# A change to a kernel

A Trainium2 kernel in Tile for eight cores. Each change is traced through the code before it is run; then its result is given, and at the end why.

## The inputs

From the reference program:

~~~python
kernel_name = 'mk_early_fusion_d1_tok_img768_r4_19c204'
~~~

The reference program's inputs, by name, type and shape, before any split over the cores:

~~~text
x: bfloat16 [16, 3, 96, 96]
txt: bfloat16 [16, 77, 192]
L0_tok_proj_w: bfloat16 [192, 768]
L0_tok_proj_b: bfloat16 [192]
L0_attn_w_qkv: bfloat16 [192, 576]
L0_attn_b_qkv: bfloat16 [576]
L0_attn_scale: bfloat16 [12]
L0_attn_w_proj: bfloat16 [192, 192]
L0_attn_b_proj: bfloat16 [192]
L0_ffn_posembed: bfloat16 [16, 192]
L0_ffn_pos_w: bfloat16 [192, 192]
L0_ffn_pos_b: bfloat16 [192]
L0_ffn_gate_w: bfloat16 [192, 192]
L0_ffn_gate_b: bfloat16 [192]
L0_ffn_eg_w: bfloat16 [16, 96, 192]
L0_ffn_eu_w: bfloat16 [16, 96, 192]
L0_ffn_ed_w: bfloat16 [16, 192, 192]
L0_ffn_sg_w: bfloat16 [192, 384]
L0_ffn_su_w: bfloat16 [192, 384]
L0_ffn_sd_w: bfloat16 [384, 192]
L0_ffn_ln_g: bfloat16 [192]
L0_ffn_ln_b: bfloat16 [192]
L0_ffn_m1_w: bfloat16 [192, 192]
L0_ffn_m1_b: bfloat16 [192]
L0_ffn_m2_w: bfloat16 [192, 192]
L0_ffn_m2_b: bfloat16 [192]
~~~

## The kernel

This version passes the check below. Parts that the changes do not touch are left out, as marked.

~~~python
import concourse.bass as bass
from concourse import mybir
A = mybir.AluOpType
F = mybir.ActivationFunctionType
X = mybir.AxisListType.X
f32 = mybir.dt.float32
bf = mybir.dt.bfloat16
h16 = mybir.dt.float16
i32 = mybir.dt.int32
PSUM = bass.MemoryType.PSUM
# ... lines 11 to 19 stand in the diff
    steps = []
    p = 1
    while p < n:
        k = p
        while k >= 1:
            comps = []
            for j in range(k % p, n - k, 2 * k):
                for i in range(k):
                    a, b = i + j, i + j + k
                    g = a // (2 * p)
                    if g == b // (2 * p) and b < real and g * 2 * p + p < real:
                        comps.append((a, b))
            steps.append((k, comps))
            k //= 2
        p *= 2
    need = set(range(keep))
    out = []
    for k, c in reversed(steps):
        cc = [(a, b, a in need, b in need) for a, b in c if a in need or b in need]
        for a, b, _, _ in cc:
            need |= {a, b}
# ... lines 41 to 43 left out
def patterns(idx):
    idx = sorted(idx)
    runs = []
    for x in idx:
        if runs and runs[-1][0] + runs[-1][1] == x:
            runs[-1][1] += 1
        else:
            runs.append([x, 1])
    res = []
    i = 0
    while i < len(runs):
        s, l = runs[i]
        st, c = 0, 1
        if i + 1 < len(runs) and runs[i + 1][1] == l:
            st = runs[i + 1][0] - s
            c = 2
            while i + c < len(runs) and runs[i + c][1] == l and runs[i + c][0] - runs[i + c - 1][0] == st:
                c += 1
        res.append([s, st, c, l])
        i += c
    out = []
    i = 0
    while i < len(res):
        s, st, c, l = res[i]
        m, big = 1, 0
        while i + m < len(res) and res[i + m][1:] == [st, c, l] and (m == 1 or res[i + m][0] - res[i + m - 1][0] == big):
            if m == 1:
                big = res[i + 1][0] - s
            m += 1
        out.append((s, big, m, st, c, l))
        i += m
    return out
def wire_ap(base, pat, shift, T):
    s, big, m, st, c, l = pat
    dims = [list(base.ap[0])]
    if m > 1:
        dims.append([big * T, m])
    if c > 1:
        dims.append([st * T, c])
    dims.append([1, l * T])
    return bass.AP(tensor=base.tensor, offset=base.offset + (s + shift) * T, ap=dims)
def lin_ap(base, pat, start, T):
    s, big, m, st, c, l = pat
    dims = [list(base.ap[0])]
    if m > 1:
        dims.append([c * l * T, m])
    if c > 1:
        dims.append([l * T, c])
    dims.append([1, l * T])
# ... lines 93 to 98 stand in the diff
    ins = {k: v[tuple(slice(None) for _ in v.shape)] for k, v in ins.items()}
    V, S, G, PE = nc.vector, nc.scalar, nc.gpsimd, nc.tensor
    g = lambda n: ins["L0_ffn_" + n]
    at = lambda n: ins["L0_attn_" + n]
    out = outs[0][:, :, :]
    es = contextlib.ExitStack()
    with es:
        es.enter_context(nc.allow_low_precision(reason="fp16 activations"))
        cp = es.enter_context(tc.tile_pool(name="const", bufs=1))
        wk = es.enter_context(tc.tile_pool(name="work", bufs=2))
        def kload(name, ap, nf, bias=None, eng=nc.sync):
            t = cp.tile([97 if bias is not None else 96, 2, nf], bf, name=name)
            eng.dma_start(out=t[0:96], in_=ap.rearrange("(c k) n -> k c n", k=96))
            if bias is not None:
                eng.dma_start(out=t[96:97, 1, :], in_=bias.unsqueeze(0))
            return t
        xim = [cp.tile([48, 6, 96], bf, name=f"xim{b}") for b in range(2)]
        txt = [cp.tile([77, 192], bf, name=f"txt{b}") for b in range(2)]
        pw = cp.tile([96, 2, 768], bf, name="pw")
        nc.sync.dma_start(out=pw[:], in_=ins["L0_tok_proj_w"].rearrange("(c e) k -> e c k", e=96))
        for b in range(2):
# ... lines 120 to 131 left out
        gw = kload("gw", g("gate_w"), 192)
        gb = cp.tile([1, 192], bf, name="gb")
        nc.sync.dma_start(out=gb[:], in_=g("gate_b").unsqueeze(0))
        wp = kload("wp", at("w_proj"), 192, at("b_proj"))
        big = cp.tile([128, 384], bf, name="big")
        G.memset(big[:], 0.0)
        G.affine_select(out=big[:, :], in_=big[:, :], compare_op=A.not_equal, fill=1.0, base=128, pattern=[[-1, 384]], channel_multiplier=1)
        ident = big[:, 128:256]
        id96 = big[0:96, 128:224]
        shiftm = big[0:77, 128 - 36:128 - 36 + NT]
        idh = cp.tile([128, 128], h16, name="idh")
        G.tensor_copy(out=idh[:], in_=ident)
        nidh = cp.tile([128, 128], h16, name="nidh")
        G.tensor_scalar(out=nidh[:], in0=ident, scalar1=-1.0, scalar2=1.0, op0=A.mult, op1=A.mult)
        id4 = cp.tile([NT, 4, NT], bf, name="id4")
        G.tensor_copy(out=id4[:], in_=big[0:NT, 128:128 + NT].unsqueeze(1).broadcast_to([NT, 4, NT]))
        maskd = cp.tile([NT, NT], bf, name="maskd")
        G.memset(maskd[:], 0.0)
        G.affine_select(out=maskd[:], in_=maskd[:], compare_op=A.not_equal, fill=-1e30, base=0, pattern=[[-1, NT]], channel_multiplier=1)
        G.memset(maskd[0:1, 0:1], 0.0)
        ones = cp.tile([NT, NT], h16, name="ones")
        G.memset(ones[:], 1.0)
        ind = cp.tile([1, NT], bf, name="ind")
        G.memset(ind[:], 0.0)
        G.memset(ind[:, 0:36], 1.0)
        mhalf = cp.tile([128, 1], f32, name="mhalf")
        G.memset(mhalf[:], -0.5)
        hm = cp.tile([96, 2, 6], f32, name="hm")
        G.memset(hm[:], 1.0)
        G.affine_select(out=hm[:], in_=hm[:], compare_op=A.is_ge, fill=0.0, base=0, pattern=[[0, 2], [-16, 6]], channel_multiplier=1)
        G.affine_select(out=hm[:], in_=hm[:], compare_op=A.is_ge, fill=0.0, base=15, pattern=[[0, 2], [16, 6]], channel_multiplier=-1)
        qm = cp.tile([96, 2, 6], f32, name="qm")
# ... lines 164 to 190 stand in the diff
        pwT = cp.tile([48, 16, 192], bf, name="pwT")
        for q in range(4):
            ps = PS([48, 4, 2, 96], bf, "pst")
            for k in range(4):
                for c in range(2):
                    PE.transpose(ps[:, k, c, :], pw[:, c, :].rearrange("e (k w) -> e k w", w=16)[:, :, 4 * q + k], id96)
            dst = pwT[:, 4 * q:4 * q + 4, :].rearrange("k a n -> k (a n)")
            src = ps[:].rearrange("k a c n -> k (a c n)")
            if q % 2:
                S.copy(out=dst, in_=src)
            else:
                V.tensor_copy(out=dst, in_=src)
        def gate_prep():
            pT = wk.tile([97, 2, 16], bf, name="pT")
            G.memset(pT[96:97], 1.0)
            ps = PS([96, 2, 16], bf, "psp")
            for c in range(2):
                PE.transpose(ps[:, c, :], pose[:, 96 * c:96 * c + 96], big[0:16, 128:144])
            V.tensor_copy(out=pT[0:96], in_=ps[:])
            pl = PS([16, 192], f32, "pl")
            PE.matmul(pl[:], lhsT=pT[0:96, 0, :], rhs=posw[0:96, 0, :], start=True, stop=False)
            PE.matmul(pl[:], lhsT=pT[:, 1, :], rhs=posw[:, 1, :], start=False, stop=True)
            mx = wk.tile([16, 1], f32, name="pmx")
            V.tensor_reduce(out=mx[:], in_=pl[:], axis=X, op=A.max, negate=True)
            pe = wk.tile([16, 192], f32, name="pe")
            sm = wk.tile([16, 1], f32, name="psm")
            S.activation(out=pe[:], in_=pl[:], func=F.Exp, bias=mx[:], accum_out=sm[:])
            V.reciprocal(out=sm[:], in_=sm[:])
            V.tensor_scalar_mul(out=pe[:], in0=pe[:], scalar1=sm[:])
            pst = PS([96, 2, 16], f32, "pst2")
            for c in range(2):
                PE.transpose(pst[:, c, :], pe[:, 96 * c:96 * c + 96], id32[0:16, 0:16])
# ... lines 223 to 229 stand in the diff
            V.tensor_tensor(out=p2[:], in0=peT[:], in1=peT[:], op=A.mult)
            bsq = wk.tile([1, 192], f32, name="bsq")
            bv = wk.tile([1, 1], f32, name="bv")
            S.activation(out=bsq[:], in_=gb[:], func=F.Square, accum_out=bv[:])
            pv = PS([1, 16], f32, "pv")
            for c in range(2):
                PE.matmul(pv[:], lhsT=vv[:, c:c + 1], rhs=p2[:, c, :], start=(c == 0), stop=(c == 1))
            ce = wk.tile([1, 16], f32, name="ce")
            V.tensor_scalar(out=ce[:], in0=pv[:], scalar1=bv[:], scalar2=0.81 / 192, op0=A.add, op1=A.mult)
# ... lines 239 to 252 stand in the diff
                PE.transpose(ps[:, c, 0:NT], src[:, 96 * c:96 * c + 96], idt[0:NT, 0:NT])
            return ps[:, :, 0:NT]
        def attention(b):
            hp = PS([NT, 192], f32, "hp")
            PE.matmul(hp[:], lhsT=shiftm, rhs=txt[b][:], start=True, stop=False)
            for w in range(16):
                PE.matmul(hp[0:36, :], lhsT=xim[b][:].rearrange("p n (m w) -> p n m w", w=16)[:, :, :, w], rhs=pwT[:, w, :], start=False, stop=False)
            PE.matmul(hp[:], lhsT=ind[:], rhs=pb[:], start=False, stop=True)
            h = wk.tile([NT, 192], f32, name="h")
            S.copy(out=h[:], in_=hp[:])
            xn = wk.tile([NT, 192], h16, name="xn")
            layernorm(h[:], xn[:], 1e-5)
            xt = xnT[b]
            S.copy(out=xt[0:96], in_=transpose2(xn, h16, idh))
            yield
            qk = PS([96, 4, NT], f32, "qk")
            for i in (2, 3, 0, 1):
                PE.matmul(qk[:, i, :], lhsT=wq[0:96, 0, 96 * i:96 * i + 96], rhs=xt[0:96, 0, :], start=True, stop=False)
                PE.matmul(qk[:, i, :], lhsT=wq[:, 1, 96 * i:96 * i + 96], rhs=xt[:, 1, :], start=False, stop=True)
            qks = wk.tile([96, 4, NT], h16, name="qks")
            S.copy(out=qks[:], in_=qk[:])
# ... lines 274 to 279 left out
            vp = PS([NT, 192], f32, "vp")
# ... lines 281 to 297 left out
                V.tensor_tensor(out=dg[:], in0=id4[:], in1=mneg[:, 4 * bk:4 * bk + 4].unsqueeze(2).broadcast_to([NT, 4, NT]), op=A.mult)
                dgs.append(dg)
            yield
            for bk in range(3):
                st = PS([NT, 4, NT], f32, "st")
                PE.matmul(st[:], lhsT=maskd[:], rhs=id4[:], start=True, stop=False)
                p = 0
                for c, h0, h1 in HS[bk]:
                    PE.matmul(st[:, p:p + h1 - h0, :], lhsT=qks[:, 2 + c, :], rhs=qe[:, c, h0:h1, :], start=False, stop=False)
                    p += h1 - h0
                PE.matmul(st[:], lhsT=ones[:], rhs=dgs[bk][:], start=False, stop=True)
                S.activation(out=PT[:, 4 * bk:4 * bk + 4, :], in_=st[:], func=F.Exp)
            o = PS([NT, 12, 17], f32, "o")
            for hh in range(12):
                PE.matmul(o[:, hh, :], lhsT=PT[:, hh, :], rhs=vaug[b][:, hh, :], start=True, stop=True)
            yield
            rd = wk.tile([NT, 12], f32, name="rd")
            V.reciprocal(out=rd[:], in_=o[:, :, 16])
            on = wk.tile([NT, 12, 16], h16, name="on")
            V.tensor_tensor(out=on[:], in0=o[:, :, 0:16], in1=rd[:].unsqueeze(2).broadcast_to([NT, 12, 16]), op=A.mult)
            S.copy(out=oT[b][0:96], in_=transpose2(on[:].rearrange("t h d -> t (h d)"), h16, idh))
# ... lines 319 to 340 stand in the diff
        nc.sync.dma_start(out=sdw[:], in_=g("sd_w").rearrange("(c k) n -> k c n", k=128))
        egu = cp.tile([96, 2, NE, 192], bf, name="egu")
        nc.sync.dma_start(out=egu[:, 0], in_=g("eg_w").rearrange("e k n -> k e n"))
        nc.sync.dma_start(out=egu[:, 1], in_=g("eu_w").rearrange("e k n -> k e n"))
        edw = cp.tile([96, NE, 2, 192], bf, name="edw")
        for c in range(2):
            nc.sync.dma_start(out=edw[:, :, c, :], in_=g("ed_w")[:, 96 * c:96 * c + 96, :].rearrange("e k n -> k e n"))
        m1 = kload("m1", g("m1_w"), 192)
        m2 = kload("m2", g("m2_w"), 192, g("m2_b"))
        cols = cp.tile([96, 3, 2], f32, name="cols")
        cols16 = cp.tile([96, 3, 2], bf, name="cols16")
# ... lines 352 to 557 stand in the diff
~~~

## The check

Each version is built for the chip and then run in the instruction-level simulator with its race detector on. The run must end, and the outputs must be finite and agree with the reference within bounds. A version can fail by a data race, a semaphore race, a deadlock, NaN or inf, wrong values, a read of memory that it has not written, or a refusal by the build. The simulator fills memory that was never written with NaN and refuses most reads of bytes that still belong to an earlier tile. Tile gives a tile its slot at its first write; tiles of one tag take their slots in the order in which the code first writes them, while other ready work may be reordered; a deadlock over slots is found when the kernel is built.

## Change 1, to the kernel above

~~~diff
--- before.py
+++ after.py
@@ -11,9 +11,12 @@
 NT = 113
 NE = 16
 ALL = ("core_a", "core_b", "hbm")
-STREAMS = [("P", 5), ("E", 7), ("D", 4)]
-f32r = mybir.dt.float32r
-EVEN = 96
+STREAMS = [("P", [("A", e) for e in range(0, 4)]), ("P", [("A", e) for e in range(4, 8)]), ("P", [("A", e) for e in range(8, 12)]),
+           ("E", [("A", e) for e in range(12, 16)]), ("E", [("B", e) for e in range(0, 4)]),
+           ("D", [("B", e) for e in range(4, 8)]), ("D", [("C", e) for e in range(0, 4)] + [("Z", 0)])]
+PEC = 0.83
+LAT = 100
+ETYPES = {"V": mybir.EngineType.DVE, "G": mybir.EngineType.Pool, "S": mybir.EngineType.Activation, "T": mybir.EngineType.PE}
 def input_shard_spec():
     return {"x": (ALL, None, None, None), "txt": (ALL, None, None)}
 def sort_steps(real=192, n=256, keep=96):
@@ -93,6 +96,95 @@
     return bass.AP(tensor=base.tensor, offset=base.offset + start * T, ap=dims)
 def pat_len(pat):
     return pat[2] * pat[4] * pat[5]
+class Plan:
+    def __init__(self, res):
+        self.ops = []
+        self.res = res
+    def add(self, eng, n, deps, fn, acq=None, rel=None, fixed=0):
+        c = {"V": 1.0417, "G": 2.156, "S": 0.833, "T": PEC}[eng] * n + {"V": 65, "G": 52, "S": 95, "T": 12}[eng] + fixed
+        self.ops.append((eng, c, [d for d in deps if d is not None], fn, acq, rel))
+        return len(self.ops) - 1
+    def order(self):
+        import heapq
+        ops = self.ops
+        n = len(ops)
+        succ = [[] for _ in range(n)]
+        indeg = [0] * n
+        for i, o in enumerate(ops):
+            for d in set(o[2]):
+                succ[d].append(i)
+                indeg[i] += 1
+        cp = [0] * n
+        for i in range(n - 1, -1, -1):
+            cp[i] = ops[i][1] + LAT + max([cp[j] for j in succ[i]], default=0)
+        free_at = dict.fromkeys("VGST", 0)
+        ready = {e: [] for e in "VGST"}
+        res = dict(self.res)
+        for i in range(n):
+            if indeg[i] == 0:
+                heapq.heappush(ready[ops[i][0]], (-cp[i], i))
+        ev, seq, now, done = [], [], 0, 0
+        while done < n:
+            for e in "VGST":
+                if free_at[e] <= now and ready[e]:
+                    held, pick = [], None
+                    while ready[e]:
+                        c = heapq.heappop(ready[e])
+                        a = ops[c[1]][4]
+                        if a and res[a] == 0:
+                            held.append(c)
+                            continue
+                        pick = c[1]
+                        break
+                    for h in held:
+                        heapq.heappush(ready[e], h)
+                    if pick is not None:
+                        if ops[pick][4]:
+                            res[ops[pick][4]] -= 1
+                        free_at[e] = now + ops[pick][1]
+                        seq.append(pick)
+                        heapq.heappush(ev, (free_at[e], 0, pick))
+            assert ev, "deadlock"
+            now, kind, i = heapq.heappop(ev)
+            if kind == 0:
+                done += 1
+                if ops[i][5]:
+                    res[ops[i][5]] += 1
+                heapq.heappush(ev, (now + LAT, 1, i))
+            else:
+                for j in succ[i]:
+                    indeg[j] -= 1
+                    if indeg[j] == 0:
+                        heapq.heappush(ready[ops[j][0]], (-cp[j], j))
+        return seq
+    def emit(self):
+        for i in self.order():
+            self.ops[i][3]()
+def chunks(idx, n):
+    res = []
+    for s0, bg, m, st, c, l in patterns(idx):
+        if m * c == 1:
+            for o in range(0, l, n):
+                res.append((s0 + o, 0, 1, 0, 1, min(n, l - o)))
+            continue
+        per = max(1, n // l)
+        if m > 1 and c <= per:
+            k = max(1, per // c)
+            for o in range(0, m, k):
+                res.append((s0 + o * bg, bg, min(k, m - o), st, c, l))
+        else:
+            for i in range(m):
+                for o in range(0, c, per):
+                    res.append((s0 + i * bg + o * st, 0, 1, st, min(per, c - o), l))
+    return res
+def flat_like(t, n, dst):
+    base = t[:, 0:n]
+    dims = [list(base.ap[0])]
+    stride = n
+    for d in list(dst.shape)[1:]:
+        stride //= d
+        dims.append([stride, d])
+    return bass.AP(tensor=base.tensor, offset=base.offset, ap=dims)
 def kernel(tc, ins, outs):
     import contextlib
     nc = tc.nc
@@ -164,27 +256,30 @@
         V.tensor_tensor(out=qm[:], in0=hm[:], in1=scl[:].rearrange("p (c h) -> p c h", c=2), op=A.mult)
         id32 = cp.tile([128, 128], f32, name="id32")
         G.tensor_copy(out=id32[:], in_=ident)
-        h2 = [cp.tile([NT, 192], f32, name=f"h2_{b}") for b in range(2)]
-        zTh = [cp.tile([96, 2, NT], h16, name=f"zTh{b}") for b in range(2)]
+        zero = cp.tile([1, 384], bf, name="zero")
+        G.memset(zero[:], 0.0)
+        h2 = [cp.tile([128, 192], f32, name=f"h2_{b}") for b in range(2)]
+        zTh = cp.tile([96, 2, 226], h16, name="zTh")
+        zT = cp.tile([97, 2, 226], f32, name="zT")
         vaug = [cp.tile([NT, 12, 17], h16, name=f"vaug{b}") for b in range(2)]
         xnT = [cp.tile([97, 2, NT], h16, name=f"xnT{b}") for b in range(2)]
         oT = [cp.tile([97, 2, NT], h16, name=f"oT{b}") for b in range(2)]
-        zT = [cp.tile([97, 2, NT], f32, name=f"zT{b}") for b in range(2)]
         for b in range(2):
             G.memset(vaug[b][:], 1.0)
             G.memset(xnT[b][96:97], 1.0)
             G.memset(oT[b][96:97], 1.0)
-            G.memset(zT[b][96:97].bitcast(f32), 1.0)
+        G.memset(zT[96:97], 1.0)
         def layernorm(src, dst, eps):
-            st = wk.tile([NT, 6], f32, name="bst")
-            mv = wk.tile([NT, 2], f32, name="bmv")
-            V.bn_stats(out=st[:], in_=src)
-            V.bn_aggr(out=mv[:], in_=st[:])
-            ve = wk.tile([NT, 1], f32, name="bve")
-            V.tensor_scalar_add(out=ve[:], in0=mv[:, 1:2], scalar1=eps)
-            rs = wk.tile([NT, 1], f32, name="brs")
-            G.tensor_tensor(out=rs[:], in0=ve[:], in1=mhalf[0:NT, :], op=A.pow)
-            V.tensor_scalar(out=dst, in0=src, scalar1=mv[:, 0:1], scalar2=rs[:], op0=A.subtract, op1=A.mult)
+            R = src.shape[0]
+            st = wk.tile([128, 6], f32, name="bst")[0:R]
+            mv = wk.tile([128, 2], f32, name="bmv")[0:R]
+            V.bn_stats(out=st, in_=src)
+            V.bn_aggr(out=mv, in_=st)
+            ve = wk.tile([128, 1], f32, name="bve")[0:R]
+            V.tensor_scalar_add(out=ve, in0=mv[:, 1:2], scalar1=eps)
+            rs = wk.tile([128, 1], f32, name="brs")[0:R]
+            G.tensor_tensor(out=rs, in0=ve, in1=mhalf[0:R, :], op=A.pow)
+            V.tensor_scalar(out=dst, in0=src, scalar1=mv[:, 0:1], scalar2=rs, op0=A.subtract, op1=A.mult)
         pa_cm = tc.tile_pool(name="psA", bufs=8, space=PSUM)
         pa = pa_cm.__enter__()
         PS = lambda shape, dt, name: pa.tile(shape, dt, name=name, tag="w")
@@ -223,7 +318,7 @@
             peT = cp.tile([96, 2, 16], f32, name="peT")
             V.tensor_copy(out=peT[:], in_=pst[:])
             vv = wk.tile([96, 2], f32, name="vvs")
-            sq = wk.tile([96, 2, 192], f32, name="gsq")
+            sq = cp.tile([96, 2, 192], f32, name="gsq")
             for c in range(2):
                 S.activation(out=sq[:, c, :], in_=gw[:, c, :], func=F.Square, accum_out=vv[:, c:c + 1])
             p2 = wk.tile([96, 2, 16], f32, name="p2")
@@ -239,14 +334,14 @@
             half = wk.tile([1, 16], f32, name="half")
             G.memset(half[:], 0.5)
             G.tensor_tensor(out=ce[:], in0=ce[:], in1=half[:], op=A.pow)
-            brow = wk.tile([1, 16, 192], f32, name="brow")
+            brow = cp.tile([1, 16, 192], f32, name="brow")
             V.tensor_tensor(out=brow[:], in0=gb[:].unsqueeze(1).broadcast_to([1, 16, 192]), in1=ce[:].unsqueeze(2).broadcast_to([1, 16, 192]), op=A.subtract)
             we = cp.tile([97, 2, 16, 192], f32, name="we")
             nc.sync.dma_start(out=we[96:97, 1], in_=brow[:])
             for e in range(16):
                 for c in range(2):
                     G.tensor_scalar(out=we[0:96, c, e, :], in0=gw[:, c, :], scalar1=peT[:, c, e:e + 1], scalar2=1.0, op0=A.mult, op1=A.mult)
-            return we
+            return we, peT
         def transpose2(src, dt, idt):
             ps = PS([96, 2, 128], dt, "ptr")
             for c in range(2):
@@ -319,22 +414,21 @@
             pp = PS([NT, 192], f32, "pp")
             PE.matmul(pp[:], lhsT=oT[b][0:96, 0, :], rhs=wp[0:96, 0, :], start=True, stop=False)
             PE.matmul(pp[:], lhsT=oT[b][:, 1, :], rhs=wp[:, 1, :], start=False, stop=True)
-            V.tensor_tensor(out=h2[b][:], in0=pp[:], in1=h[:], op=A.add)
+            V.tensor_tensor(out=h2[b][0:NT], in0=pp[:], in1=h[:], op=A.add)
             yield
             z = wk.tile([NT, 192], f32, name="z")
-            layernorm(h2[b][:], z[:], 1e-5)
+            layernorm(h2[b][0:NT], z[:], 1e-5)
             tr = transpose2(z, f32, id32)
-            S.copy(out=zT[b][0:96], in_=tr)
-            V.tensor_copy(out=zTh[b][:], in_=tr)
-            yield z
+            S.copy(out=zT[0:96, :, NT * b:NT * b + NT], in_=tr)
+            V.tensor_copy(out=zTh[:, :, NT * b:NT * b + NT], in_=tr)
+            yield
         gens = [attention(0), attention(1)]
-        zs = [None, None]
-        we = None
+        we = peT = None
         for stage in range(6):
             for b in range(2):
-                zs[b] = next(gens[b])
+                next(gens[b])
             if stage == 0:
-                we = gate_prep()
+                we, peT = gate_prep()
         sgw = kload("sgw", g("sg_w"), 384)
         suw = kload("suw", g("su_w"), 384)
         sdw = cp.tile([128, 3, 192], bf, name="sdw")
@@ -352,206 +446,283 @@
         for i, n in enumerate(("ln_g", "ln_b", "m1_b")):
             nc.sync.dma_start(out=cols16[:, i, :], in_=g(n).rearrange("(c k) -> k c", k=96))
         G.tensor_copy(out=cols[:], in_=cols16[:])
+        gwf = cp.tile([97, 2, 192], f32, name="gwf")
+        G.tensor_copy(out=gwf[0:96], in_=gw[:])
+        gb32 = cp.tile([1, 192], f32, name="gb32")
+        G.tensor_copy(out=gb32[:], in_=gb[:])
+        nc.sync.dma_start(out=gwf[96:97, 1, :], in_=gb32[:])
+        h2r = [h2[0], cp.tile([128, 192], f32, name="h2B")]
+        nc.sync.dma_start(out=h2r[0][NT:128, :], in_=h2[1][0:15, :])
+        nc.sync.dma_start(out=h2r[1][0:98, :], in_=h2[1][15:NT, :])
+        xz = cp.tile([97, 2, 16, 2], f32, name="xz")
+        G.memset(xz[96:97], 1.0)
+        for c in range(2):
+            G.tensor_tensor(out=xz[0:96, c], in0=peT[:, c, :].unsqueeze(2).broadcast_to([96, 16, 2]), in1=zT[0:96, c, 224:226].unsqueeze(1).broadcast_to([96, 16, 2]), op=A.mult)
+        zrow = {k: cp.tile([128, 192], h16, name="zrow" + k) for k in "ABC"}
+        zrow["Z"] = cp.tile([32, 192], h16, name="zrowZ")
+        zz = cp.tile([96, 2, 16, 2], h16, name="zz")
+        G.tensor_copy(out=zz[:], in_=zTh[:, :, 224:226].unsqueeze(2).broadcast_to([96, 2, 16, 2]))
+        for kind in "ABCZ":
+            ps = PS([128, 192], f32, "zrp")
+            for c in range(2):
+                dst = lambda p0, p1: ps[p0:p1, 96 * c:96 * c + 96]
+                if kind == "A":
+                    PE.matmul(dst(0, 128), lhsT=zTh[:, c, 0:128], rhs=idh[0:96, 0:96], start=True, stop=True)
+                elif kind == "B":
+                    for i in range(2):
+                        PE.matmul(dst(64 * i, 64 * i + 64), lhsT=zTh[:, c, 128:192], rhs=idh[0:96, 0:96], start=True, stop=True)
+                elif kind == "C":
+                    for i in range(4):
+                        PE.matmul(dst(32 * i, 32 * i + 32), lhsT=zTh[:, c, 192:224], rhs=idh[0:96, 0:96], start=True, stop=True)
+                else:
+                    PE.matmul(dst(0, 32), lhsT=zz[:, c].rearrange("p e t -> p (e t)"), rhs=idh[0:96, 0:96], start=True, stop=True)
+            (S.copy if kind in "AC" else V.tensor_copy)(out=zrow[kind][:], in_=ps[0:32] if kind == "Z" else ps[:])
         streams = []
+        for si, (kind, colz) in enumerate(STREAMS):
+            T = len(colz)
+            D = cp.tile([128, 192, T], f32, name=f"D{si}")
+            tmp = cp.tile([128, 96, T], f32, name=f"tmp{si}") if kind != "E" else None
+            D16 = D[:].rearrange("p w t -> p (w t)").bitcast(h16).rearrange("p (w t two) -> p w t two", t=T, two=2)
+            streams.append(dict(kind=kind, T=T, cols=colz, D=D, D16=D16, tmp=tmp, i=si))
         nk = 0
-        for b in range(2):
-            e0 = 0
-            for kind, T in STREAMS:
-                si = len(streams)
-                D = cp.tile([NT, 192, T], f32, name=f"D{si}")
-                tmp = cp.tile([NT, 96, T], f32, name=f"tmp{si}") if kind != "E" else None
-                D16 = D[:].rearrange("p w t -> p (w t)").bitcast(h16).rearrange("p (w t two) -> p w t two", t=T, two=2)
-                streams.append(dict(kind=kind, T=T, b=b, e0=e0, D=D, D16=D16, tmp=tmp, i=si))
-                e0 += T
-        for j in range(len(STREAMS)):
-            for b in range(2):
-                s = streams[b * len(STREAMS) + j]
-                T, e0, D16 = s["T"], s["e0"], s["D16"]
-                G.tensor_copy(out=D16[:, :, :, 0], in_=zs[b][:].unsqueeze(2).broadcast_to([NT, 192, T]))
-                for c in range(0, T, 2):
-                    n = min(2, T - c)
-                    e = e0 + c
-                    kp = PS([NT, 2, 192], f32, "kp")
-                    PE.matmul(kp[:, 0:n, :], lhsT=zT[b][0:96, 0, :], rhs=we[0:96, 0, e:e + n, :], start=True, stop=False)
-                    PE.matmul(kp[:, 0:n, :], lhsT=zT[b][:, 1, :], rhs=we[:, 1, e:e + n, :], start=False, stop=True)
-                    dst = D16[:, :, c:c + n, 1].rearrange("p w t -> p t w")
-                    if nk % 2:
-                        V.tensor_copy(out=dst, in_=kp[:, 0:n, :])
+        for s in streams:
+            T, D16 = s["T"], s["D16"]
+            c = 0
+            while c < T:
+                kind, e = s["cols"][c]
+                n = 1
+                while c + n < T and s["cols"][c + n] == (kind, e + n):
+                    n += 1
+                if kind == "Z":
+                    G.memset(s["D"][32:128, :, c:c + n], 0.0) if False else None
+                    for p0 in (32, 64, 96):
+                        G.memset(s["D"][p0:p0 + 32, :, c:c + n], 0.0)
+                R = 32 if kind == "Z" else 128
+                G.tensor_copy(out=D16[0:R, :, c:c + n, 0], in_=zrow[kind][:].unsqueeze(2).broadcast_to([R, 192, n]))
+                for j in range(0, n, 2):
+                    m = min(2, n - j)
+                    kp = PS([128, 2, 192], f32, "kp")
+                    if kind == "Z":
+                        for k in range(2):
+                            PE.matmul(kp[0:32, 0, :], lhsT=xz[0:96 + k, k].rearrange("p e t -> p (e t)"), rhs=gwf[0:96 + k, k, :], start=(k == 0), stop=(k == 1))
                     else:
-                        S.copy(out=dst, in_=kp[:, 0:n, :])
+                        G_ = {"A": 1, "B": 2, "C": 4}[kind]
+                        W_ = 128 // G_
+                        t0 = {"A": 0, "B": 128, "C": 192}[kind]
+                        for i in range(G_):
+                            for k in range(2):
+                                ee = e + j + (16 // G_) * i
+                                PE.matmul(kp[W_ * i:W_ * i + W_, 0:m, :], lhsT=zT[0:96 + k, k, t0:t0 + W_], rhs=we[0:96 + k, k, ee:ee + m, :], start=(k == 0), stop=(k == 1))
+                    dst = D16[0:R, :, c + j:c + j + m, 1].rearrange("p w t -> p t w")
+                    (V.tensor_copy if nk % 2 else S.copy)(out=dst, in_=kp[0:R, 0:m, :])
                     nk += 1
+                c += n
         pa_cm.__exit__(None, None, None)
         pe_ = es.enter_context(tc.tile_pool(name="psE", bufs=4, space=PSUM, reuse_waits="tile"))
         yps = es.enter_context(tc.tile_pool(name="psY", bufs=1, space=PSUM, reuse_waits="tile"))
         pw_ = es.enter_context(tc.tile_pool(name="psW", bufs=3, space=PSUM, reuse_waits="tile"))
         PW = lambda shape, dt, name: pw_.tile(shape, dt, name=name, tag="w")
-        def hv(ap):
-            a = [list(d) for d in ap.ap]
-            return ap.bitcast(h16)
-        def chunk_idx(idx, n):
-            pt = patterns(idx)
-            res = []
-            for p in pt:
-                s0, bg, m, st, c, l = p
-                if l >= n:
-                    for o in range(0, l, n):
-                        assert m * c == 1 or l <= n
-                    if m * c == 1:
-                        for o in range(0, l, n):
-                            res.append([(s0 + o, 0, 1, 0, 1, min(n, l - o))])
-                        continue
-                runs = [s0 + i * bg + j * st for i in range(m) for j in range(c)]
-                per = max(1, n // l)
-                if m > 1 and c <= per:
-                    k = max(1, per // c)
-                    for o in range(0, m, k):
-                        res.append([(s0 + o * bg, bg, min(k, m - o), st, c, l)])
-                else:
-                    for i in range(m):
-                        for o in range(0, c, per):
-                            res.append([(s0 + i * bg + o * st, 0, 1, st, min(per, c - o), l)])
-            return [q for r in res for q in r]
-        def step(s, comps, k):
+        hw = es.enter_context(tc.tile_pool(name="hid", bufs=4))
+        plan = Plan({"E": 4, "W": 3, "X": 3})
+        hv = lambda ap: ap.bitcast(h16)
+        def step(s, comps, k, prev):
             T = s["T"]
             base = s["D"][:].rearrange("p w t -> p (w t)")
             both_idx = [a for a, _, x, y in comps if x and y]
             both = patterns(both_idx)
             oa = patterns([a for a, _, x, y in comps if x and not y])
             ob = patterns([a for a, _, x, y in comps if y and not x])
-            pos = 0
+            cur = []
             if s["kind"] == "E":
                 pend = []
-                for pt in chunk_idx(both_idx, 256 // T):
+                for pt in chunks(both_idx, 256 // T):
                     n = pat_len(pt) * T * 2
-                    ps = pe_.tile([NT, 512], f32, name="eps", tag="e")
-                    PE.matmul(ps[:, 0:n], lhsT=idh[0:NT, 0:NT], rhs=hv(wire_ap(base, pt, 0, T)), start=True, stop=False)
-                    PE.matmul(ps[:, 0:n], lhsT=idh[0:NT, 0:NT], rhs=hv(wire_ap(base, pt, k, T)), start=False, stop=False)
-                    pend.append((pt, n, ps))
+                    box = {}
+                    def mm1(pt=pt, n=n, box=box):
+                        box["ps"] = ps = pe_.tile([128, 512], f32, name="eps", tag="e")
+                        PE.matmul(ps[:, 0:n], lhsT=idh[:], rhs=hv(wire_ap(base, pt, 0, T)), start=True, stop=False)
+                        PE.matmul(ps[:, 0:n], lhsT=idh[:], rhs=hv(wire_ap(base, pt, k, T)), start=False, stop=False)
+                    pend.append((pt, n, box, plan.add("T", 2 * n, prev, mm1, acq="E")))
+                mids = []
                 for pt in both:
-                    a, b2 = wire_ap(base, pt, 0, T), wire_ap(base, pt, k, T)
-                    V.tensor_tensor(out=a, in0=a, in1=b2, op=A.max)
-                for pt, n, ps in pend:
-                    PE.matmul(ps[:, 0:n], lhsT=nidh[0:NT, 0:NT], rhs=hv(wire_ap(base, pt, 0, T)), start=False, stop=True)
-                    dst = hv(wire_ap(base, pt, k, T))
-                    S.copy(out=dst, in_=flat_like(ps, n, dst))
+                    def mx(pt=pt):
+                        a, b2 = wire_ap(base, pt, 0, T), wire_ap(base, pt, k, T)
+                        V.tensor_tensor(out=a, in0=a, in1=b2, op=A.max)
+                    mids.append(plan.add("V", pat_len(pt) * T, prev + [p[3] for p in pend], mx))
+                for pt, n, box, p in pend:
+                    def mm2(pt=pt, n=n, box=box):
+                        PE.matmul(box["ps"][:, 0:n], lhsT=nidh[:], rhs=hv(wire_ap(base, pt, 0, T)), start=False, stop=True)
+                    def ev(pt=pt, n=n, box=box):
+                        dst = hv(wire_ap(base, pt, k, T))
+                        S.copy(out=dst, in_=flat_like(box["ps"], n, dst))
+                    q = plan.add("T", n, mids + [p], mm2)
+                    cur.append(plan.add("S", n, [q], ev, rel="E"))
             else:
                 tb = s["tmp"][:].rearrange("p w t -> p (w t)")
+                pos = 0
                 for pt in both:
                     a, b2, t = wire_ap(base, pt, 0, T), wire_ap(base, pt, k, T), lin_ap(tb, pt, pos, T)
+                    n = pat_len(pt) * T
                     pos += pat_len(pt)
+                    mx = lambda o, a=a, b2=b2, op=A.max: V.tensor_tensor(out=o, in0=a, in1=b2, op=op)
                     if s["kind"] == "P":
-                        G.tensor_tensor(out=t.bitcast(i32), in0=a.bitcast(i32), in1=b2.bitcast(i32), op=A.add)
-                        V.tensor_tensor(out=a, in0=a, in1=b2, op=A.max)
-                        G.tensor_tensor(out=b2.bitcast(i32), in0=t.bitcast(i32), in1=a.bitcast(i32), op=A.subtract)
+                        x = plan.add("G", n, prev, lambda a=a, b2=b2, t=t: G.tensor_tensor(out=t.bitcast(i32), in0=a.bitcast(i32), in1=b2.bitcast(i32), op=A.add))
+                        y = plan.add("V", n, prev + [x], lambda mx=mx, a=a: mx(a))
+                        cur.append(plan.add("G", n, [y], lambda a=a, b2=b2, t=t: G.tensor_tensor(out=b2.bitcast(i32), in0=t.bitcast(i32), in1=a.bitcast(i32), op=A.subtract)))
                     else:
-                        V.tensor_tensor(out=t, in0=a, in1=b2, op=A.max)
-                        V.tensor_tensor(out=b2, in0=a, in1=b2, op=A.min)
-                        S.copy(out=a, in_=t)
-            for pt in oa:
-                a, b2 = wire_ap(base, pt, 0, T), wire_ap(base, pt, k, T)
-                V.tensor_tensor(out=a, in0=a, in1=b2, op=A.max)
-            for pt in ob:
-                a, b2 = wire_ap(base, pt, 0, T), wire_ap(base, pt, k, T)
-                V.tensor_tensor(out=b2, in0=a, in1=b2, op=A.min)
-        def flat_like(ps, n, dst):
-            base = ps[:, 0:n]
-            shp = list(dst.shape)[1:]
-            dims = [list(base.ap[0])]
-            stride = n
-            for d in shp:
-                stride //= d
-                dims.append([stride, d])
-            return bass.AP(tensor=base.tensor, offset=base.offset, ap=dims)
-        zero = cp.tile([1, 384], bf, name="zero")
-        G.memset(zero[:], 0.0)
-        Y = yps.tile([NT, 2, 192], f32, name="Y")
-        def ymm(b, lhsT, rhs):
-            PE.matmul(Y[:, b, :], lhsT=lhsT, rhs=rhs, start=False, stop=False, skip_group_check=True)
+                        x = plan.add("V", n, prev, lambda mx=mx, t=t: mx(t))
+                        y = plan.add("V", n, prev + [x], lambda mx=mx, b2=b2: mx(b2, op=A.min))
+                        cur += [y, plan.add("S", n, [x, y], lambda a=a, t=t: S.copy(out=a, in_=t))]
+            for pts, sh, op in ((oa, 0, A.max), (ob, k, A.min)):
+                for pt in pts:
+                    def one(pt=pt, sh=sh, op=op):
+                        V.tensor_tensor(out=wire_ap(base, pt, sh, T), in0=wire_ap(base, pt, 0, T), in1=wire_ap(base, pt, k, T), op=op)
+                    cur.append(plan.add("V", pat_len(pt) * T, prev, one))
+            return cur
+        Y = yps.tile([128, 2, 192], f32, name="Y")
+        vTA = cp.tile([96, 16, 128], bf, name="vTA")
+        vTB = cp.tile([96, 16, 98], bf, name="vTB")
+        def ymm(part, lhsT, rhs):
+            PE.matmul(Y[0:128 if part == 0 else 98, part, :], lhsT=lhsT, rhs=rhs, start=False, stop=False, skip_group_check=True)
         def yflat(start, stop):
-            PE.matmul(Y[:].rearrange("t b n -> t (b n)"), lhsT=zero[:, 0:NT], rhs=zero[:], start=start, stop=stop, skip_group_check=True)
-        def shared():
-            yflat(True, False)
-            for b in range(2):
-                sl = wk.tile([128, 3, NT], f32, name="sl")
-                hid = wk.tile([128, 3, NT], h16, name="shid")
-                gp = PW([128, 3, NT], f32, "sgp")
-                up = PW([128, 3, NT], f32, "sup")
-                for t, w in ((gp, sgw), (up, suw)):
+            PE.matmul(Y[:].rearrange("t b n -> t (b n)"), lhsT=zero[:, 0:128], rhs=zero[:], start=start, stop=stop, skip_group_check=True)
+        PARTS = ((0, 128), (128, 98))
+        yops = []
+        y0 = plan.add("T", 384, [], lambda: yflat(True, False))
+        def shared(part):
+            t0, n = PARTS[part]
+            bx = {}
+            def up_mm(key, w):
+                def f():
+                    t = bx[key] = PW([128, 3, 128], f32, "s" + key)
                     for i in range(3):
                         for c in range(2):
-                            PE.matmul(t[:, i, :], lhsT=w[:, c, 128 * i:128 * i + 128], rhs=zTh[b][:, c, :], start=(c == 0), stop=(c == 1))
-                S.activation(out=sl[:], in_=gp[:], func=F.Silu)
-                V.tensor_tensor(out=hid[:], in0=up[:], in1=sl[:], op=A.mult)
+                            PE.matmul(t[:, i, 0:n], lhsT=w[:, c, 128 * i:128 * i + 128], rhs=zTh[:, c, t0:t0 + n], start=(c == 0), stop=(c == 1))
+                return f
+            def silu():
+                bx["sl"] = hw.tile([128, 3, 128], f32, name="sl")
+                S.activation(out=bx["sl"][:, :, 0:n], in_=bx["g"][:, :, 0:n], func=F.Silu)
+            def mul():
+                bx["h"] = hw.tile([128, 3, 128], h16, name="shid")
+                V.tensor_tensor(out=bx["h"][:, :, 0:n], in0=bx["u"][:, :, 0:n], in1=bx["sl"][:, :, 0:n], op=A.mult)
+            def dn():
                 for i in range(3):
-                    ymm(b, hid[:, i, :], sdw[:, i, :])
-        def post1(s):
-            b, T, K, si = s["b"], s["T"], s["D16"], s["i"]
-            vv = wk.tile([NT, T, 96], bf, name="vv")
-            ex = wk.tile([NT, T, 96], f32, name="ex")
-            sm = wk.tile([NT, T], f32, name="sm")
-            nm = wk.tile([NT, T], f32, name="nm")
-            V.tensor_scalar_mul(out=nm[:], in0=K[:, 0, :, 1], scalar1=-1.0)
+                    ymm(part, bx["h"][:, i, 0:n], sdw[:, i, :])
+            a = plan.add("T", 6 * n, [], up_mm("g", sgw), acq="W")
+            b = plan.add("T", 6 * n, [a], up_mm("u", suw), acq="W")
+            c = plan.add("S", 3 * n, [a], silu, rel="W")
+            d = plan.add("V", 3 * n, [b, c], mul, rel="W", fixed=60)
+            yops.append(plan.add("T", 3 * 192, [d, y0], dn))
+        def post1(s, prev):
+            T, K = s["T"], s["D16"]
+            bx = {}
+            def neg():
+                for nm, sh, dt in (("vv", [128, T, 96], bf), ("ex", [128, T, 96], h16), ("sm", [128, T], f32), ("nm", [128, T], f32)):
+                    bx[nm] = cp.tile(sh, dt, name=f"{nm}{s['i']}")
+                V.tensor_scalar_mul(out=bx["nm"][:], in0=K[:, 0, :, 1], scalar1=-1.0)
+            a = plan.add("V", T, prev, neg)
+            es_ = []
             for c in range(T):
-                S.activation(out=ex[:, c, :], in_=K[:, 0:96, c, 1], func=F.Exp, bias=nm[:, c:c + 1], accum_out=sm[:, c:c + 1])
-            V.reciprocal(out=sm[:], in_=sm[:])
-            for c in range(T):
-                V.scalar_tensor_tensor(out=vv[:, c, :], in0=ex[:, c, :], scalar=sm[:, c:c + 1], in1=K[:, 0:96, c, 0], op0=A.mult, op1=A.mult)
-            vp = PW([96, T, 128], bf, "vp")
-            for c in range(T):
-                PE.transpose(vp[:, c, 0:NT], vv[:, c, :], big[0:NT, 128:128 + NT])
-            vT = cp.tile([96, T, NT], bf, name=f"vT{si}")
-            S.copy(out=vT[:], in_=vp[:, :, 0:NT])
-            s["vT"] = vT
-        def post2(s):
-            b, T = s["b"], s["T"]
-            for c in range(T):
-                e = s["e0"] + c
-                gu = PW([96, 4, NT], f32, "gu")
+                es_.append(plan.add("S", 96, [a], lambda c=c: S.activation(out=bx["ex"][:, c, :], in_=K[:, 0:96, c, 1], func=F.Exp, bias=bx["nm"][:, c:c + 1], accum_out=bx["sm"][:, c:c + 1]), fixed=190))
+            r = plan.add("V", 8 * T, es_, lambda: V.reciprocal(out=bx["sm"][:], in_=bx["sm"][:]))
+            ms = [plan.add("V", 96, [r], lambda c=c: V.scalar_tensor_tensor(out=bx["vv"][:, c, :], in0=bx["ex"][:, c, :], scalar=bx["sm"][:, c:c + 1], in1=K[:, 0:96, c, 0], op0=A.mult, op1=A.mult)) for c in range(T)]
+            def tr():
+                bx["vp"] = vp = PW([96, T, 128], bf, "vp")
+                for c in range(T):
+                    PE.transpose(vp[:, c, :], bx["vv"][:, c, :], ident)
+            t = plan.add("T", 128 * T, ms, tr, acq="W")
+            c = 0
+            groups = []
+            while c < T:
+                kind, e = s["cols"][c]
+                n = 1
+                while c + n < T and s["cols"][c + n] == (kind, e + n):
+                    n += 1
+                groups.append((kind, e, c, n))
+                c += n
+            for gi, (kind, e, c, n) in enumerate(groups):
+                def ev(kind=kind, e=e, c=c, n=n):
+                    vp = bx["vp"]
+                    if kind == "A":
+                        S.copy(out=vTA[:, e:e + n, :], in_=vp[:, c:c + n, :])
+                    elif kind in "BC":
+                        q, w, t0 = (2, 64, 0) if kind == "B" else (4, 32, 64)
+                        for i in range(q):
+                            ee = e + i * (16 // q)
+                            S.copy(out=vTB[:, ee:ee + n, t0:t0 + w], in_=vp[:, c:c + n, w * i:w * i + w])
+                    else:
+                        S.copy(out=vTB[:, :, 96:98], in_=vp[:, c, 0:32].rearrange("p (e t) -> p e t", t=2))
+                o = plan.add("S", 128 * n, [t], ev, rel="W" if gi == len(groups) - 1 else None, fixed=0 if kind in "AZ" else 200)
+                for i in range(n):
+                    done.setdefault((kind, e + i), o)
+        done = {}
+        def post2(part, e):
+            n = PARTS[part][1]
+            src = vTA if part == 0 else vTB
+            deps = [done["A", e]] if part == 0 else [done["B", e % 8], done["C", e % 4], done["Z", 0]]
+            bx = {}
+            def up():
+                bx["gu"] = gu = PW([96, 4, 128], f32, "gu")
                 for i in range(4):
-                    PE.matmul(gu[:, i, :], lhsT=egu[:, i // 2, e, 96 * (i % 2):96 * (i % 2) + 96], rhs=s["vT"][:, c, :], start=True, stop=True)
-                sl = wk.tile([96, 2, NT], f32, name="esl")
-                S.activation(out=sl[:], in_=gu[:, 0:2, :], func=F.Silu)
-                hid = wk.tile([96, 2, NT], bf, name="ehid")
-                V.tensor_tensor(out=hid[:], in0=gu[:, 2:4, :], in1=sl[:], op=A.mult)
+                    PE.matmul(gu[:, i, 0:n], lhsT=egu[:, i // 2, e, 96 * (i % 2):96 * (i % 2) + 96], rhs=src[:, e, :], start=True, stop=True)
+            def silu():
+                bx["sl"] = hw.tile([96, 2, 128], f32, name="esl")
+                S.activation(out=bx["sl"][:, :, 0:n], in_=bx["gu"][:, 0:2, 0:n], func=F.Silu)
+            def mul():
+                bx["h"] = hw.tile([96, 2, 128], bf, name="ehid")
+                V.tensor_tensor(out=bx["h"][:, :, 0:n], in0=bx["gu"][:, 2:4, 0:n], in1=bx["sl"][:, :, 0:n], op=A.mult)
+            def dn():
                 for i in range(2):
-                    ymm(b, hid[:, i, :], edw[:, e, i, :])
-        order = [streams[b * len(STREAMS) + j] for j in range(len(STREAMS)) for b in range(2)]
+                    ymm(part, bx["h"][:, i, 0:n], edw[:, e, i, :])
+            a = plan.add("T", 4 * n, deps, up, acq="W")
+            b = plan.add("S", 2 * n, [a, silu_gate], silu)
+            c = plan.add("V", 2 * n, [b], mul, rel="W", fixed=60)
+            yops.append(plan.add("T", 2 * 192, [c, y0], dn))
         SS = sort_steps()
-        for s in order:
+        for s in streams:
+            prev = []
             for k, comps in SS:
-                step(s, comps, k)
-            post1(s)
-        shared()
-        for s in order:
-            post2(s)
-        yflat(False, True)
-        fin = cp.tile([NT, 2, 192], bf, name="fin")
-        for b in range(2):
-            yn = wk.tile([NT, 192], h16, name="yn")
-            layernorm(Y[:, b, :], yn[:], 1e-6)
+                prev = step(s, comps, k, prev)
+            post1(s, prev)
+        silu_gate = plan.add("T", 1, list(set(done.values())), lambda: None)
+        for part in range(2):
+            shared(part)
+        for part in range(2):
+            for e in range(NE):
+                post2(part, e)
+        plan.add("T", 384, yops, lambda: yflat(False, True))
+        with tc.manual_schedule(engines=set(ETYPES.values())):
+            plan.emit()
+        fin = [cp.tile([128, 192], bf, name=f"fin{p}") for p in range(2)]
+        for p in range(2):
+            n = PARTS[p][1]
+            yn = wk.tile([128, 192], h16, name="yn")
+            layernorm(Y[0:n, p, :], yn[0:n], 1e-6)
             ps = PW([96, 2, 128], h16, "ptr2")
             for c in range(2):
-                PE.transpose(ps[:, c, 0:NT], yn[:, 96 * c:96 * c + 96], idh[0:NT, 0:NT])
-            ynT = wk.tile([96, 2, NT], h16, name="ynT")
-            aT = wk.tile([97, 2, NT], h16, name="aT")
+                PE.transpose(ps[:, c, 0:n], yn[0:n, 96 * c:96 * c + 96], idh[0:n, 0:n])
+            ynT = wk.tile([96, 2, 128], h16, name="ynT")
+            aT = wk.tile([97, 2, 128], h16, name="aT")
             G.memset(aT[96:97], 1.0)
             for c in range(2):
-                S.activation(out=ynT[:, c, :], in_=ps[:, c, 0:NT], func=F.Identity, scale=cols[:, 0, c:c + 1], bias=cols[:, 1, c:c + 1])
-            ap_ = PW([96, 2, NT], f32, "aps")
+                S.activation(out=ynT[:, c, 0:n], in_=ps[:, c, 0:n], func=F.Identity, scale=cols[:, 0, c:c + 1], bias=cols[:, 1, c:c + 1])
+            ap_ = PW([96, 2, 128], f32, "aps")
             for i in range(2):
                 for c in range(2):
-                    PE.matmul(ap_[:, i, :], lhsT=m1[:, c, 96 * i:96 * i + 96], rhs=ynT[:, c, :], start=(c == 0), stop=(c == 1))
-                S.activation(out=aT[0:96, i, :], in_=ap_[:, i, :], func=F.Silu, bias=cols[:, 2, i:i + 1])
-            op = PW([NT, 192], f32, "op")
-            PE.matmul(op[:], lhsT=aT[0:96, 0, :], rhs=m2[0:96, 0, :], start=True, stop=False)
-            PE.matmul(op[:], lhsT=aT[:, 1, :], rhs=m2[:, 1, :], start=False, stop=True)
-            V.tensor_tensor(out=fin[:, b, :], in0=op[:], in1=h2[b][:], op=A.add)
-        every = cp.tile([NT, 8, 384], bf, name="every")
+                    PE.matmul(ap_[:, i, 0:n], lhsT=m1[:, c, 96 * i:96 * i + 96], rhs=ynT[:, c, 0:n], start=(c == 0), stop=(c == 1))
+                S.activation(out=aT[0:96, i, 0:n], in_=ap_[:, i, 0:n], func=F.Silu, bias=cols[:, 2, i:i + 1])
+            op = PW([128, 192], f32, "op")
+            PE.matmul(op[0:n], lhsT=aT[0:96, 0, 0:n], rhs=m2[0:96, 0, :], start=True, stop=False)
+            PE.matmul(op[0:n], lhsT=aT[:, 1, 0:n], rhs=m2[:, 1, :], start=False, stop=True)
+            V.tensor_tensor(out=fin[p][0:n], in0=op[0:n], in1=h2r[p][0:n], op=A.add)
+        G.memset(fin[1][96:128, :], 0.0) if False else None
+        every = cp.tile([128, 8, 2, 192], bf, name="every")
         with tc.collective(replica_groups=[list(range(8))], shared_outs=[every[:]], sems=1) as cc:
             (recv,) = cc.sems
-            cc.remote_dma_broadcast_einops(every[:], fin[:].rearrange("p b d -> p (b d)"), remote_sem=recv, repeat="R p f -> S p R f")
-            cc.wait_inc(recv, 16, acquire=[every[:]])
-        ov = out.rearrange("(r i) t d -> t r i d", i=2)
-        ev = every[:].rearrange("p r (i d) -> p r i d", i=2)
-        nc.sync.dma_start(out=ov[0:112], in_=ev[0:112])
-        nc.scalar.dma_start(out=ov[112:113], in_=ev[112:113])
+            cc.remote_dma_broadcast_einops(every[:, :, 0, :], fin[0][:], remote_sem=recv, repeat="R p f -> S p R f")
+            cc.remote_dma_broadcast_einops(every[0:98, :, 1, :], fin[1][0:98, :], remote_sem=recv, repeat="R p f -> S p R f")
+            cc.wait_inc(recv, 32, acquire=[every[:]])
+        of = out.flatten_outer_dims().rearrange("(r t) d -> t r d", r=8)
+        nc.sync.dma_start(out=of[0:128], in_=every[:, :, 0, :])
+        nc.scalar.dma_start(out=of[128:224], in_=every[0:96, :, 1, :])
+        nc.sync.dma_start(out=of[224:226], in_=every[96:98, :, 1, :])
~~~

### Trace

1. Hunks in diff order.
 - Constants: `STREAMS` becomes seven lists of columns (kinds A, B, C, Z); `PEC`, `LAT` and `ETYPES` are added.
 - `Plan`, `chunks`, `flat_like`: a list scheduler with counters "E", "W", "X".
 - Persistent tiles: `zero`, `h2` at 128 rows, joint `zTh` and `zT` of 226 tokens; `layernorm` takes its row count from `src`.
 - `gate_prep`: `gsq` and `brow` move to `cp`; it also returns `peT`.
 - Attention tail: writes slices of the joint `zT`/`zTh`.
 - Set-up: `gwf`, `gb32`, `h2r`, `xz`, `zz`, `zrow`; PSUM tag "w" of psA.
 - Streams: `D`, `tmp`, `kp` with column tiles.
 - Sort, `post1`, `post2`, `shared`: become plan operations; PSUM tags "e" (4) and "w" (3); SBUF pool `hid` (4 per tag); `vTA`, `vTB`.
 - Tail: `fin` in two parts, two broadcasts on `recv`, wait of 32, three stores.

2. Token regrouping. Are all 226 tokens covered? A holds 0..127 with 16 experts over four streams, B holds 128..191 twice (experts e and e+8), C holds 192..223 four times (e+4i), Z holds 224..225 times 16 experts in 32 rows. In `vTB`, B goes to columns 0..63, C to 64..95, Z to 96..97. Those 98 columns match `PARTS[1]`, and every expert is filled.

3. Column tiles. `dst(32 * i, 32 * i + 32)` and `kp[W_ * i:W_ * i + W_]` start at 0/32/64/96, starts which the Trainium skill's TensorE page allows for column tiles. Each `start=True` clears only its own quadrants of the bank, and the c=0 group is complete before c=1 begins, so no partial sum is lost. Sizes: `kp` is 2*192*4 = 1536 B, `vp` at T=5 is 1280 B, `Y` is 1536 B. Each fits a 2 KiB bank.

4. Z rows and fresh memory. Could unwritten rows reach the sort? Rows 32..127 of column Z are set by `for p0 in (32, 64, 96)`; rows 0..31 get `zrow["Z"]` and `kp[0:32]`. `xz[96:97]` is one, and `gwf[96:97, 1]` arrives by DMA. The bias row lacks the `ce` shift for Z, but that shift is constant over the wires and drops out of softmax. `zT[96:97]` is set before use. No hole here.

5. Residual. `h2r[0][NT:128]` gets rows 0..14 of sample 1, and `h2r[1][0:98]` gets rows 15..112: 113+15 = 128 and 98. The attention writes only `h2[b][0:NT]`, so the added rows do not collide.

6. Sort dependencies. Does dropping older steps from `prev` lose an edge? Each operation depends on all final operations of the step before, which themselves followed the earlier step. In kind D, `cur += [y, ...]` includes the copy back. The chain is complete.

7. Counter W in the plan. It starts at 3. Acquirers are `up_mm("g")`, `up_mm("u")`, `tr` and `up` of `post2`. Releases: `silu` of shared for g, `mul` for u, the last `ev` of a stream for `vp`, and `mul` in `post2` for `gu`. Shared first: both "g" operations take two, one "u" takes the third; `silu` needs only `a`, so a slot returns. Shared drains.

8. Now `post2`. For part 0, `up` depends on `done["A", e]` only, and takes a W. Its release lies in `mul`, which needs `silu`, and `silu` has `[a, silu_gate]`. `silu_gate` depends on `list(set(done.values()))`, the evacuations of all seven streams. Each of those needs its `tr`, with `acq="W"`. Question: can three `up` operations hold all W while some stream has not yet had its `tr`?

9. Nothing in `order()` reserves a slot: `if a and res[a] == 0` holds an operation back, and otherwise the highest ready `cp` is taken. A `tr` has a longer critical path than an `up`, but that helps only once it is ready. An early A stream makes four `up` operations ready, enough to take all three slots.

10. Would the streams finish together? A full step has 96 comparators. Three P streams put 96*12*2*2.156 = 4967 ns per step on G, before overheads. Two E streams put 96*8*2*3*0.83 = 3825 ns on PE, and V carries about 96*(29+9)*1.0417 = 3800 ns before overheads. The E chain for one stream is about 2.8 us and P's about 2.4 us, so V tends to favour E. Over 36 steps (fewer comparators in the last ones) P trails E by tens of microseconds.

11. Could the `exp` work hide that gap? Each exp costs 96*0.833+95+190 = 365 ns, 29 of them about 10.6 us on S, and they precede evacuations. If all sorts ended within that span, the `tr` operations would keep taking W first. The gap estimated in step 10 exceeds it.

12. Follow it: stream 3 (E, A 12..15) ends, its `tr` takes one W, and `ev` returns it. 100 ns later `up` for e=12, 13, 14 are ready; PE has idle time, so W goes 3, 2, 1, 0. Their `silu` waits for `silu_gate`. Streams 0..2 finish sorting, and their `tr` is held with `res["W"] == 0`. No event can raise W, so the heap drains and `assert ev, "deadlock"` fires while `plan.emit()` runs. That is a cycle over slots, found at build.

13. A second place: `hid` has 4 buffers per tag but no counter. `dn` has the lowest `cp`, so PE may emit several `up` before it; a `mul` needing a fifth `ehid` could then wait for a `dn` behind an `up` that needs that `mul`'s W. This points the same way, later in the list.

14. Tail. Both broadcasts raise `recv`, and `wait_inc(recv, 32)` covers both before `every` is read. Stores cover rows 0..127, 128..223, 224..225. Nothing here precedes step 12.

15. Ranking: the W cycle between early `up` operations and late `tr` operations is met first, while the order is computed. It rests on cost estimates, but the margin is wide. The forecast is a deadlock over the psW slots at build.

Verdict before the run: it deadlocks (chance of passing: 13 in 100).

### Result

The version deadlocked.

~~~text
concourse.bass_interp.DeadlockException: Deadlock detected!
Tile ehid_2417 (needed by I-2418, InstTensorTensor from kernel.py::673) is waiting for a slot of tag 'ehid' (without tag= or offset=, a tile's tag is its name) of pool 'hid' (bufs=4); all of that tag's slots are held by ehid_2381, ehid_2388, ehid_2402, ehid_2408.
Tile gu_2426 (needed by I-2427, InstMatmult from kernel.py::667) is waiting for a slot of tag 'w' of pool 'psW' (bufs=3); all of that tag's slots are held by gu_2397, gu_2412, gu_2419.
If the tiles on a line above must be live at the same time, raise bufs= for their tag or give some of them another tag.
Core 0, ins I-2428, InstMatmult from kernel.py::667 deadlocked waiting for instruction I-2427, InstMatmult from kernel.py::667 to start in instruction I-2428
Core 0, ins I-2429, InstMatmult from kernel.py::667 deadlocked waiting for instruction I-2427, InstMatmult from kernel.py::667 to start in instruction I-2429
Core 0, ins I-2432, InstTensorTensor from kernel.py::673 deadlocked waiting for instruction I-2418, InstTensorTensor from kernel.py::673 to start in instruction I-2432
Core 0, ins I-2435, InstMatmult from kernel.py::586 deadlocked waiting for instruction I-2430, InstMatmult from kernel.py::667 to start in instruction I-2435
Core 0, ins I-2436, InstMatmult from kernel.py::586 deadlocked waiting for instruction I-2435, InstMatmult from kernel.py::586 to start in instruction I-2436
Core 0, ins I-2438, InstTensorTensor from kernel.py::673 deadlocked waiting for instruction I-2432, InstTensorTensor f
~~~

## Trying a fix

Step 13 found this. Four `ehid` tiles fill `hid`; `ehid_2417` makes multiply I-2418 wait, while `gu_2426` lacks a slot of "w" (3) and I-2427 keeps down matmul I-2435 behind it on PE. The plan must count `ehid` from `mul` to `dn`. The message is cut.

~~~diff
--- before.py
+++ after.py
@@ -524,5 +524,5 @@
         PW = lambda shape, dt, name: pw_.tile(shape, dt, name=name, tag="w")
         hw = es.enter_context(tc.tile_pool(name="hid", bufs=4))
-        plan = Plan({"E": 4, "W": 3, "X": 3})
+        plan = Plan({"E": 4, "W": 3, "X": 3, "H": 4})
         hv = lambda ap: ap.bitcast(h16)
         def step(s, comps, k, prev):
@@ -677,6 +677,6 @@
             a = plan.add("T", 4 * n, deps, up, acq="W")
             b = plan.add("S", 2 * n, [a, silu_gate], silu)
-            c = plan.add("V", 2 * n, [b], mul, rel="W", fixed=60)
-            yops.append(plan.add("T", 2 * 192, [c, y0], dn))
+            c = plan.add("V", 2 * n, [b], mul, acq="H", rel="W", fixed=60)
+            yops.append(plan.add("T", 2 * 192, [c, y0], dn, rel="H"))
         SS = sort_steps()
         for s in streams:
~~~

With "H" at 4, a fifth `mul` is ordered only after a `dn`, and `dn` acquires nothing, so the counter always refills. `esl` lives inside a `gu` lifetime, at most 3; `sl` and `shid` occur twice. The order before `silu_gate` stays as it was, so the W cycle of step 12 stays absent. The remaining risk is a fault in the tail or in the values, which the deadlock hid. Chance of passing: 82 in 100.

The patched version passed the check.

The run confirms the "H" counter and shows no second fault; the patched version was not run on a chip. The patch cures the fault: it adds an order under which four `ehid` slots suffice, and gives up listing a fifth `mul` before a `dn`. Another place to mend is `acq="W"` on `up`: `post2` can take W before `silu_gate`, and only the estimated costs keep a stream's `tr` from being shut out.

## Why change 1 failed

A tile waits until a slot of its tag is free, as the message states, and under `manual_schedule` the engines keep the order of the list that `order()` made and `plan.emit()` wrote out. That list must therefore not put the last reader that frees a slot behind work that waits, directly or through others, for that slot. The plan counted the slots of "w" but not those of `ehid`, so it could do so. Before the change the code wrote each expert's `mul` and then its down matmuls in turn, with no hand-made list that could put later experts' work between them.

On a chip. The build stops while the instructions are being ordered, so no program exists and nothing reaches a chip.

The trace in hindsight. The deadlock was forecast, but by a wrong leading cause; step 13 held the real one: "a `mul` needing a fifth `ehid` could then wait for a `dn` behind an `up`".

Step 12, "`assert ev, "deadlock"` fires", is false: `order()` finished and instructions were emitted, among them a `mul` of `post2`, which follows `silu_gate` and so all stream evacuations. The patched version keeps that W and `silu_gate` arrangement and passes. Step 15, "the W cycle" that "is met first" and "the margin is wide", falls with it; it rested on the cost estimates of steps 10 and 11. Step 10's "P trails E by tens of microseconds" and step 11's "exceeds it" cannot hold either: with such a gap PE would have been idle long enough for three `up` operations to take every W before the last `tr`, and `order()` would not have finished.

Step 13's "`dn` has the lowest `cp`" is slightly off: the final `yflat` has 318.72+12+100 = 430.72, against 861.44 for a `dn` of `post2`. Such a `dn` still ranks below every `up`, whose chain leads through it.

To carry over. When a hand-written list scheduler fixes the order of emission, check that every pool tag whose live tiles can outnumber its slots has a counter, taken no later than the tile's first write and returned by its last reader, or is bounded by another counter, or is listed so that no last reader stands behind work that waits for its slot.
